# A change to a kernel

A Trainium2 kernel in raw Bass. Each change is traced through the code before it is run; then its result is given, and at the end why.

## The inputs

From the reference program:

~~~python
kernel_name = 'mk_hybrid_d2_jaxref_r8_969c8b'
~~~

The reference program's inputs, by name, type and shape:

~~~text
L0_attn_a_x: float32 [16, 256, 128]
L0_attn_a_w_aq: float32 [128, 8, 128]
L0_attn_a_w_ak: float32 [128, 8, 128]
L0_attn_a_w_av: float32 [128, 8, 128]
L0_attn_a_w_ao: float32 [8, 128, 128]
L0_attn_b_W_qkv: float32 [128, 3072]
L0_attn_b_b_qkv: float32 [3072]
L0_attn_b_W_out: float32 [1024, 128]
L0_attn_b_b_out: float32 [128]
L0_ffn_ln1_w: float32 [128]
L0_ffn_ln1_b: float32 [128]
L0_ffn_w_qkv: float32 [128, 384]
L0_ffn_w_proj: float32 [128, 128]
L0_ffn_ln2_w: float32 [128]
L0_ffn_ln2_b: float32 [128]
L0_ffn_gate_w: float32 [128, 8]
L0_ffn_gate_b: float32 [8]
L0_ffn_w1: float32 [8, 128, 512]
L0_ffn_w2: float32 [8, 512, 128]
L1_attn_a_Wq: float32 [128, 128]
L1_attn_a_bq: float32 [128]
L1_attn_a_Wk: float32 [128, 128]
L1_attn_a_bk: float32 [128]
L1_attn_a_Wv: float32 [128, 128]
L1_attn_a_bv: float32 [128]
L1_attn_a_Wo: float32 [128, 128]
L1_attn_a_bo: float32 [128]
L1_attn_a_scale: float32 [1]
L1_attn_b_ln1_g: float32 [128]
L1_attn_b_ln1_b: float32 [128]
L1_attn_b_in_proj_w: float32 [128, 512]
L1_attn_b_conv_w: float32 [256, 1, 4]
L1_attn_b_conv_b: float32 [256]
L1_attn_b_x_proj_w: float32 [256, 32]
L1_attn_b_dt_proj_w: float32 [16, 256]
L1_attn_b_dt_proj_b: float32 [256]
L1_attn_b_A_log: float32 [256, 16]
L1_attn_b_D_skip: float32 [256]
L1_attn_b_out_proj_w: float32 [256, 128]
L1_attn_b_ln2_g: float32 [128]
L1_attn_b_ln2_b: float32 [128]
L1_attn_b_q_w: float32 [128, 128]
L1_attn_b_k_w: float32 [128, 32]
L1_attn_b_v_w: float32 [128, 32]
L1_attn_b_o_w: float32 [128, 128]
L1_attn_b_ln3_g: float32 [128]
L1_attn_b_ln3_b: float32 [128]
L1_attn_b_w1: float32 [128, 512]
L1_attn_b_w2: float32 [512, 128]
L1_attn_b_w3: float32 [128, 512]
L1_ffn_Wq: float32 [128, 128]
L1_ffn_bq: float32 [128]
L1_ffn_Wk: float32 [128, 128]
L1_ffn_bk: float32 [128]
L1_ffn_Wv: float32 [128, 128]
L1_ffn_bv: float32 [128]
L1_ffn_Wo: float32 [128, 128]
L1_ffn_bo: float32 [128]
L1_ffn_ln1_g: float32 [128]
L1_ffn_ln1_b: float32 [128]
L1_ffn_ln2_g: float32 [128]
L1_ffn_ln2_b: float32 [128]
L1_ffn_gate_w: float32 [128, 8]
L1_ffn_gate_b: float32 [8]
L1_ffn_W1: float32 [8, 128, 512]
L1_ffn_b1: float32 [8, 512]
L1_ffn_W2: float32 [8, 512, 128]
L1_ffn_b2: float32 [8, 128]
~~~

## The kernel

This version passes the check below. Parts that the changes do not touch are left out, as marked.

~~~python
from contextlib import ExitStack
import concourse.bass as bass
from concourse import mybir
import numpy as np
F32 = mybir.dt.float32
BF16 = mybir.dt.bfloat16
F32R = mybir.dt.float32r
I32 = mybir.dt.int32
U32 = mybir.dt.uint32
ALU = mybir.AluOpType
ACT = mybir.ActivationFunctionType
AX = mybir.AxisListType
P = 128
SEQS, L, D = 16, 256, 128
TILES = SEQS * L // P
QT = L // P
TURNS = SEQS // 2
GT = 2 * QT
GN = GT * P
# ... lines 20 to 22 left out
    def __init__(self, sem, per=1, lead=0):
        self.sem = sem
        self.per, self.lead = per, lead
    def at(self, i, k=1):
        return i * self.per + (k + self.lead)
class Chain:
    def __init__(self, eng, own, i):
        self.eng, self.own, self.i, self.n = eng, own, i, 0
# ... lines 31 to 33 left out
    def settle(self):
        self.eng.wait_ge(self.own.sem, self.own.at(self.i, self.n))
# ... lines 36 to 39 left out
def allocator(nc, ctx, prefix):
# ... lines 41 to 45 left out
    def sb(name, shape, dt=F32):
        return ctx.enter_context(nc.sbuf_tensor(prefix + name, shape, dt))
    def ps(name, shape=(P, 512), dt=F32):
        return ctx.enter_context(nc.psum_tensor(prefix + name, list(shape), dt))
    def sig(name, per=1, lead=0):
        sem = nc.alloc_semaphore(prefix + name)
        held.append(sem)
        return Signal(sem, per, lead)
    return sb, ps, sig
def per_feature(t, k=0):
    return t[:, k:k + 1]
class Norm:
    def __init__(self, sb, sig, name, tiles=GT, per=1):
# ... lines 59 to 65 left out
    def statistics(self, dve, chain, hold, src):
# ... lines 67 to 69 left out
        dve.sem_inc(hold, 1)
# ... lines 71 to 74 left out
    def apply(self, dve, chain, i, s, src, dst):
        dve.wait_ge(self.rstd_ready.sem, self.rstd_ready.at(i, s + 1))
        for t in range(self.tiles):
            chain.step(dve.tensor_scalar(dst(t), src(t), self.mv[:, t, 0:1], self.rstd[:, t:t + 1],
                                         ALU.subtract, ALU.mult))
    def on_vector(self, dve, chain, hold, i, src, dst):
        self.statistics(dve, chain, hold, src)
        self.apply(dve, chain, i, 0, src, dst)
    def on_pool(self, pool, core, i, s=0):
# ... lines 84 to 87 left out
def await_(eng, signal, count):
    if count > 0:
        eng.wait_ge(signal.sem, count)
def small_attention(nc, core, name, *, src, norms, affine, w, q_scale, bq=None, bk=None, bv=None,
                    rope=None, causal=False, finish, out_norm=None, prefetch=None):
    H, DH = 16, 8
    SLOTS = 16
    UNITS = 16
    SENDS = 16 * 5
    ZEROED = (4, 3)
    SRC = core.X if src == "X" else core.Y
    DST = core.X if finish == "X_plus" else core.Y
    keeps = finish in ("y_plus", "y_norm")
# ... lines 101 to 109 stand in the diff
            plan = {3: "mt1", 4: "v", 5: "n0", 6: "n1", 7: "h", 9: "qk", 10: "on", 11: "mt0", 13: "out"}
        ahead = {"h": 3, "qk": 3, "qq": 3, "kk": 3, "v": 2, "mt0": 1, "mt1": 0, "n0": -1, "n1": -1, "on": -1,
                 "out": -1}
        ROUNDS = range(-3, SEQS + 1)
# ... lines 114 to 116 left out
        turn_of, place = {}, 0
        for r in ROUNDS:
            for u in range(SLOTS):
                key = due(r, u)
                if key[0]:
                    turn_of[key] = place
# ... lines 123 to 131 left out
        hT = sb("hT", [P, L])
# ... lines 133 to 137 left out
        Vp = sb("Vp", [P, 3, QT, H, 32])
# ... lines 139 to 143 left out
        rden = sb("rden", [P, QT, H])
        on = sb("on", [P, QT, D])
        onT = sb("onT", [P, L])
        fin = sb("fin", [P, QT, D]) if finish == "y_norm" else None
        ostats = sb("ostats", [P, QT, 6])
        omv = sb("omv", [P, QT, 2])
        ove = sb("ove", [P, QT])
# ... lines 151 to 157 stand in the diff
        scored, maxed = sig("scored", 16), sig("maxed", 16)
        max_parted = sig("max_parted", 2)
        turned, exped = sig("turned", UNITS), sig("exped", UNITS)
        masked = sig("masked", UNITS)
# ... lines 162 to 173 left out
            return P if causal and qt == 0 else L
        def normed_tile(n, t):
            if norms == 2:
                return hn[:, t, :]
# ... lines 178 to 183 stand in the diff
            def step(self, ins):
                ins.then_inc(self.ended.sem, 1)
                self.n += 1
            def settle(self):
                self.eng.wait_ge(self.ended.sem, self.n)
        @block.sync
        def _(sp):
            if prefetch:
                prefetch(sp)
            def store(n):
# ... lines 194 to 196 left out
                for part in range(2):
                    sp.dma_start(core.bounce[n % 2, 0, part].rearrange("b r c -> r b c"),
                                 parts[:, part, 0].bitcast(F32)[:, None].to_broadcast([P, 2, L]))\
                        .then_inc(stored.sem, 16)
                    sp.dma_start(core.bounce[n % 2, 1, :, part].rearrange("a r c -> r a c"),
                                 parts[:, part, 1].bitcast(F32)[:, None].to_broadcast([P, 2, L]))\
# ... lines 203 to 236 left out
        def _(pool):
            own = Steps(pool, pool_step)
            def normalise(n):
# ... lines 240 to 242 left out
                await_(pool, f_made, turn_of["h", n - 1] + 1 if n else 0)
# ... lines 244 to 264 left out
            def advance(n):
                if finish == "X_plus":
                    pool.wait_ge(normed.sem, normed.at(n))
                    pool.tensor_tensor(out=stream(core.X, n), in0=stream(core.X, n),
                                       in1=w["bo"][:, None, :].to_broadcast([P, QT, D]), op=ALU.add)\
                        .then_inc(advanced.sem, 1)
                elif finish == "y_norm":
                    await_(pool, f_made, turn_of["h", n] + 1)
                    pool.tensor_tensor(out=stream(core.Y, n), in0=stream(core.Y, n),
                                       in1=out_norm[1][:, None, :].to_broadcast([P, QT, D]), op=ALU.add)\
                        .then_inc(advanced.sem, 1)
# ... lines 276 to 287 stand in the diff
                pool.tensor_tensor(out=parts[:, 1], in0=full[:], in1=parts[:, 0], op=ALU.subtract)\
                    .then_inc(parted.sem, 1)
            def part_max(n, jp):
                pool.wait_ge(maxed.sem, maxed.at(n, 8 * jp + 8))
                await_(pool, f_made, turn_of[f"mt{jp}", n - 1] + 1 if n else 0)
# ... lines 293 to 306 left out
            def hide(r, first, last):
                for u in range(first, last):
                    if causal and inside(r):
                        jp, kt, m = u // 8, u // 4 % 2, u % 4
                        block_ = probT[jp][:, kt, m, :, tile(kt)]
                        pool.wait_ge(exped.sem, exped.at(r, u + 1))
# ... lines 313 to 345 left out
        def _(act):
            def ones(b):
                act.wait_ge(zeroed[b].sem, 1)
                for hp in range(2):
                    act.activation(K[64:68, b, hp].rearrange("p l i q -> p l (i q)"),
                                   core.pick[64:68, :, None].to_broadcast([4, 2, 4 * L]), ACT.Copy)\
                        .then_inc(zeroed[b].sem, 1)
            if rope and not isinstance(q_scale, float):
                for x in (w["q"], w["qr"], bq[0], bq[1]):
                    act.activation(x, x, ACT.Copy, scale=q_scale).then_inc(scaled.sem, 1)
            def given(n, x):
                act.wait_ge(f_made.sem, turn_of[x, n] + 1)
# ... lines 358 to 371 stand in the diff
                        given(n, x)
                        jp = int(x[2])
# ... lines 374 to 384 stand in the diff
                        act.wait_ge(weighed.sem, weighed.at(n, jp + 1))
                        await_(act, f_made, turn_of["n1", n - 1] + 1 if n else 0)
                        act.activation(oT[:, 2 * jp:2 * jp + 2, :], O[:].rearrange("p (j q) -> p j q", j=2), ACT.Copy)\
                            .then_inc(oT_copied.sem, 1)
            for r in ROUNDS:
                for u in range(SLOTS):
                    if inside(r):
                        jp, kt, m = u // 8, u // 4 % 2, u % 4
                        q0 = first_query(kt)
# ... lines 394 to 400 stand in the diff
        def _(dve):
            own = Steps(dve, dve_step)
            def statistics(n):
                for t in range(QT):
# ... lines 405 to 414 left out
                await_(dve, max_parted, max_parted.at(n - 1, jp + 1))
                dve.tensor_reduce(out=rowmax[:, jp, qt, 2 * pair:2 * pair + 2],
                                  in_=S[a % 2][:].rearrange("p (j k) -> p j k", j=2)[:, :, 0:keys(qt)],
                                  op=ALU.max, axis=AX.X, negate=True).then_inc(maxed.sem, 1)
# ... lines 419 to 431 stand in the diff
                        dve.wait_ge(f_made.sem, turn_of[x, n] + 1)
                        await_(dve, parted, parted.at(n - 1))
                        if bias is not None and n == 0:
                            dve.wait_ge(scaled.sem, 4)
                        for m in range(2):
                            got = F[:, m * L:(m + 1) * L]
                            if bias is not None:
                                ins = dve.scalar_tensor_tensor(out=rt[:, int(k), m, :], in0=got, scalar=bias[m],
                                                               in1=rope[m], op0=ALU.add, op1=ALU.mult)
                            else:
# ... lines 442 to 448 stand in the diff
                        dst = Vp[:, n % 3, :, :, 0:DH]
                        got = F[:, 0:L].rearrange("p (t h d) -> p t h d", t=QT, h=H)
# ... lines 451 to 459 stand in the diff
                        dve.wait_ge(f_made.sem, turn_of[x, n] + 1)
                        await_(dve, f_made, turn_of["on", n - 1] + 1 if n else 0)
                        own.step(dve.reciprocal(rden[:, t, :], nat[:, :, DH]))
# ... lines 463 to 484 stand in the diff
                for t in range(QT):
                    own.step(dve.bn_aggr(omv[:, t, :], ostats[:, t, :]))
                own.settle()
# ... lines 488 to 512 left out
            own.step(dve.memset(Vp[:, 0:2, :, :, DH:32], 0.0))
            own.step(dve.memset(Vp[:, 2:3], 0.0))
            own.settle()
            own.step(dve.memset(Vp[:, :, :, :, DH:DH + 1], 1.0))
            own.settle()
            dve.sem_inc(cleared.sem, 1)
# ... lines 519 to 525 left out
                    if u == 2 and out_norm and inside(r - 2):
                        finish_norm(r - 2)
            if out_norm:
                finish_norm(SEQS - 1)
# ... lines 530 to 544 stand in the diff
                    both = {"qk": ("q", "k"), "qq": ("q", "qr"), "kk": ("k", "kr")}[x]
                    for m in range(2):
                        ins = pe.matmul(F[:, m * L:(m + 1) * L], w[both[m]], hT[:], start=True, stop=True)
                elif x == "v":
                    claim(x, n)
                    for t in range(QT):
                        ins = pe.matmul(F[:, tile(t)], hT[:, tile(t)], w["v"], start=True, stop=True)
                elif x in ("mt0", "mt1"):
# ... lines 553 to 555 left out
                    for t in range(QT):
                        ins = pe.matmul(F[:, tile(t)], maxparts[:, jp, t], core.ident16[:], start=True, stop=True)
                elif x in ("n0", "n1"):
                    t = int(x[1])
                    pe.wait_ge(oT_copied.sem, oT_copied.at(n, 2))
                    claim(x, n)
# ... lines 562 to 571 stand in the diff
                ins.then_inc(f_made.sem, 1)
            def score(n, a):
                jp, qt, pair = a // 8, a // 4 % 2, a % 4
                if a % 8 == 0:
# ... lines 576 to 578 left out
                if causal:
                    pe.matmul(out[:, :, tile(qt)], core.ident16[:], core.causal16[:, None, :].to_broadcast([P, 2, P]),
# ... lines 581 to 583 left out
                                skip_group_check=causal)
                ins.then_inc(scored.sem, 1)
            def turn(n, u):
                jp, kt, m = u // 8, u // 4 % 2, u % 4
# ... lines 588 to 595 stand in the diff
                ins.then_inc(turned.sem, 1)
            def weigh(n, jp, j2):
                pe.wait_ge(exped.sem, exped.at(n, 8 * jp + 8))
                if n == 0 and jp == 0 and j2 == 0:
# ... lines 600 to 604 left out
                for kt in range(QT):
                    q0 = first_query(kt)
                    for g in range(4):
                        ins = pe.matmul(O[32 * g:32 * g + 32, j2 * L + q0:(j2 + 1) * L],
                                        Vp[:, n % 3, kt, 4 * (2 * jp + j2) + g, :],
                                        probT[jp][:, kt, 2 * j2 + g // 2, g % 2, q0:L],
# ... lines 611 to 625 left out
def wide_attention(nc, core, name, *, heads_per_step, w, w_loaded, rope=None, bq=None, bk=None, bv=None,
                   q_scale=1.0, slopes=None, bo=None, prefetch=None):
    STEPS = 8
    AHEAD = 2
    HS = heads_per_step
    DH = P // HS
    SLOTS = 4
    US = 2 * HS
    UNITS = STEPS * US
# ... lines 635 to 643 left out
    for w_ in range(UNITS):
# ... lines 645 to 650 left out
    with ExitStack() as ctx:
        sb, ps, sig = allocator(nc, ctx, name)
        F = [ps("F0"), ps("F1")]
        S = [ps("S0"), ps("S1")]
        T = ps("T")
        O = [ps("O0"), ps("O1")]
        Z = None if merged else ps("Z")
        raw = sb("raw", [P, GT, D])
        yn = sb("yn", [P, GT, D])
        hT = sb("hT", [P, GN])
# ... lines 661 to 683 left out
        ready = {x: sig("ready_" + x, STEPS, 1) if rope else taken[x] for x in "qk"}
        k_zeroed = sig("k_zeroed")
        scored = sig("scored", UNITS, SLOTS * US)
        maxed = sig("maxed", UNITS, 2)
# ... lines 688 to 690 left out
        exped = sig("exped", UNITS, 4)
        inverted = sig("inverted", UNITS)
        divided = sig("divided", UNITS)
        turned = sig("turned", UNITS, 4)
        turn_copied = sig("turn_copied", UNITS, 4)
        pv_done = sig("pv_done", UNITS, SLOTS * US)
# ... lines 697 to 701 left out
        def bank(x, m):
            return F[[(y, n % STEPS if y in "qkv" else n) for y, n in uses]
                     .index((x, m % STEPS if x in "qkv" else m)) % 2]
        def turns(eng, turn):
            turn(0, True, False)
            with eng.Fori(1, TURNS - 1) as i:
# ... lines 708 to 718 left out
        def _(pool):
# ... lines 720 to 725 left out
            if rope:
                for x in "qk":
                    pool.sem_inc(ready[x].sem, ready[x].lead)
            def rotate(i, x, m):
                n = "qk".index(x)
                pool.wait_ge(taken[x].sem, taken[x].at(i, m + 1))
                pool.wait_ge(scored.sem, scored.at(i, (m + 1 - SLOTS) * US))
                dst = qT[:, m % SLOTS, :] if x == "q" else kT[:, m % SLOTS, 0, :]
                pool.tensor_tensor(out=dst, in0=rt[:, n, 0, :], in1=rt[:, n, 1, :], op=ALU.add)\
                    .then_inc(ready[x].sem, 1)
            def turn(i, first, last):
                for w_ in range(UNITS):
                    if rope:
                        for x, m in projections(w_, last):
                            if x in "qk":
# ... lines 741 to 744 left out
                    for n, (a, b) in enumerate(parts):
                        ins = pool.tensor_tensor(out=prob[:, w_ % 4, a:b], in0=prob[:, w_ % 4, a:b],
                                                 in1=rden[:, w_ % 4, n:n + 1].to_broadcast([P, b - a]), op=ALU.mult)
                    ins.then_inc(divided.sem, 1)
            ln.on_pool(pool, core, 0)
            if rope:
                for x, m in head:
                    if x in "qk":
# ... lines 753 to 755 left out
        def _(act):
            for g in (taken["h"], exped, oT_copied, yT_copied, o_copied) + (() if rope else (taken["k"],)) \
                    + ((taken["v"],) if bv is None else ()):
                act.sem_inc(g.sem, g.lead)
            if HS == 2:
                act.wait_ge(k_zeroed.sem, 1)
            def front_h(i, s):
                act.wait_ge(made["h"].sem, made["h"].at(i, s + 1))
                act.activation(hT[:], bank("h", 1)[:], ACT.Copy).then_inc(taken["h"].sem, 1)
            def evacuate(i, x, m):
                if x == "k" and not rope:
                    act.wait_ge(made["k"].sem, made["k"].at(i, m + 1))
                    act.wait_ge(scored.sem, scored.at(i, (m + 1 - SLOTS) * US))
                    for j in range(HS):
                        rows = slice(j * DH, (j + 1) * DH)
                        ins = act.activation(kT[rows, m % SLOTS, j, :], bank("k", m)[rows, :], ACT.Identity,
                                             bias=bk[rows, m % STEPS:m % STEPS + 1])
                    ins.then_inc(taken["k"].sem, 1)
                if x == "v" and bv is None:
                    act.wait_ge(made["v"].sem, made["v"].at(i, m + 1))
                    act.wait_ge(pv_done.sem, pv_done.at(i, (m + 1 - SLOTS) * US))
                    act.activation(V[:, m % SLOTS], bank("v", m)[:].rearrange("p (t d) -> p t d", t=GT),
                                   ACT.Copy).then_inc(taken["v"].sem, 1)
            def exponentials(i, w_):
                act.wait_ge(maxed.sem, maxed.at(i, w_ + 1))
                act.wait_ge(turned.sem, turned.at(i, w_ - 3))
                for n, (a, b) in enumerate(parts):
                    ins = act.activation(prob[:, w_ % 4, a:b], biased[:, w_ % 2, a:b], ACT.Exp, scale=-1.0,
                                         bias=nmax[:, w_ % 4, n:n + 1], accum_out=total[:, w_ % 4, n:n + 1])
                ins.then_inc(exped.sem, 1)
            def copy_out(i, w_):
                m = (w_ - LAG - 2) // US
                if (w_ - LAG - 2) % US == US - 1:
                    act.wait_ge(pv_done.sem, pv_done.at(i, (m + 1) * US))
                    act.wait_ge(projected.sem, projected.at(i, m - 1))
                    act.activation(oT[:, m % 2, :], O[m % 2][:], ACT.Copy).then_inc(oT_copied.sem, 1)
            def copy_y(i, s):
                act.wait_ge(projected.sem, projected.at(i, (s + 1) * STEPS))
                act.activation(yT[:], Z[:], ACT.Copy).then_inc(yT_copied.sem, 1)
            def copy_sum(i, s, q):
                act.wait_ge(pv_done.sem, pv_done.at(i, (s + 1) * UNITS - 1 + q))
                act.activation(yT[:, q * L:(q + 1) * L], O[q][:, 0:L], ACT.Copy).then_inc(o_copied.sem, 1)
                if q == 1:
                    act.wait_ge(o_copied.sem, o_copied.at(i, 2 * s + 2))
                    act.sem_inc(yT_copied.sem, 1)
            def copy_turned(i, w_):
                act.wait_ge(turned.sem, turned.at(i, w_ + 1))
                act.wait_ge(pv_done.sem, pv_done.at(i, w_ - 3))
                act.activation(probT[:, w_ % 4, :], T[:, 0:WIDE], ACT.Copy).then_inc(turn_copied.sem, 1)
            def turn(i, first, last):
                for w_ in range(UNITS):
# ... lines 807 to 819 left out
            if slopes:
                for h in range(len(slopes)):
                    act.activation(added[:, h, :], core.distance, ACT.Copy, scale=slopes[h]).then_inc(added_made.sem, 1)
            front_h(0, 0)
            if merged:
                for b in range(2):
                    act.wait_ge(wvo_made.sem, b + 1)
                    act.activation(wvo[:, 4 * b:4 * b + 4, :], O[b][:].rearrange("p (h m) -> p h m", h=4), ACT.Copy)\
# ... lines 828 to 831 left out
            if merged:
                for w_ in range(UNITS, UNITS + LAG):
# ... lines 834 to 836 left out
            else:
                for w_ in range(UNITS, UNITS + LAG + 2):
# ... lines 839 to 841 left out
        def _(dve):
            if HS == 2:
                dve.memset(kT[:], 0.0).then_inc(k_zeroed.sem, 1)
            for g in (taken["q"], taken["out"], turn_copied, maxed) + ((taken["k"],) if rope else ()) \
                    + ((taken["v"],) if bv is not None else ()):
                dve.sem_inc(g.sem, g.lead)
# ... lines 848 to 857 left out
            def front_apply(i, s):
# ... lines 859 to 861 left out
                dve.sem_inc(normed.sem, 1)
            def evacuate(i, x, m):
                if rope and x in "qk":
                    n = "qk".index(x)
                    cos, sin = rope[n]
                    psum = bank(x, m)[:].rearrange("p (s q) -> p s q", s=2)
                    dve.wait_ge(made[x].sem, made[x].at(i, m + 1))
                    dve.wait_ge(ready[x].sem, ready[x].at(i, m))
                    dve.tensor_tensor(out=rt[:, n, 0, :].rearrange("p (s q) -> p s q", s=2), in0=psum,
                                      in1=cos[:, None, :].to_broadcast([P, 2, L]), op=ALU.mult)
                    for lo, hi in ((0, P // 2), (P // 2, 0)):
                        ins = dve.tensor_tensor(
                            out=rt[lo:lo + P // 2, n, 1, :].rearrange("p (s q) -> p s q", s=2),
                            in0=psum[hi:hi + P // 2],
                            in1=sin[hi:hi + P // 2, None, :].to_broadcast([P // 2, 2, L]), op=ALU.mult)
                    ins.then_inc(taken[x].sem, 1)
                elif x == "q":
                    dve.wait_ge(made["q"].sem, made["q"].at(i, m + 1))
                    dve.wait_ge(scored.sem, scored.at(i, (m + 1 - SLOTS) * US))
                    dve.tensor_scalar(qT[:, m % SLOTS, :], bank("q", m)[:], bq[:, m % STEPS:m % STEPS + 1], q_scale,
                                      ALU.add, ALU.mult).then_inc(taken["q"].sem, 1)
                elif x == "v" and bv is not None:
# ... lines 884 to 886 left out
                    dve.tensor_tensor(out=V[:, m % SLOTS], in0=bank("v", m)[:].rearrange("p (t d) -> p t d", t=GT),
                                      in1=bv[:, None, cols].to_broadcast([P, GT, P]),
                                      op=ALU.add).then_inc(taken["v"].sem, 1)
            def maximum(i, w_):
                dve.wait_ge(scored.sem, scored.at(i, w_ + 1))
                dve.wait_ge(exped.sem, exped.at(i, w_ - 1))
                dve.sem_inc(hold, 1)
# ... lines 894 to 899 left out
            def invert(i, w_):
                dve.wait_ge(exped.sem, exped.at(i, w_ + 1))
                dve.reciprocal(rden[:, w_ % 4, :], total[:, w_ % 4, :]).then_inc(inverted.sem, 1)
            def copy_turned(i, w_):
                dve.wait_ge(turned.sem, turned.at(i, w_ + 1))
                dve.wait_ge(pv_done.sem, pv_done.at(i, w_ - 3))
                dve.tensor_copy(probT[:, w_ % 4, :], T[:, 0:WIDE]).then_inc(turn_copied.sem, 1)
            def tail(i, s):
                got = bank("out", -1)[:].rearrange("p (t d) -> p t d", t=GT)
                onto = core.X[:, bass.ds(i * GT + s * GT, GT), :]
                dve.wait_ge(made["out"].sem, made["out"].at(i, s + 1))
                if bo is None:
                    dve.tensor_tensor(out=onto, in0=got, in1=onto, op=ALU.add).then_inc(taken["out"].sem, 1)
                    return
                dve.tensor_tensor(out=fin[:], in0=got, in1=bo[:, None, :].to_broadcast([P, GT, D]),
                                  op=ALU.add).then_inc(taken["out"].sem, 1)
                dve.wait_ge(taken["out"].sem, taken["out"].at(i, s + 1))
                dve.tensor_tensor(out=onto, in0=fin[:], in1=onto, op=ALU.add).then_inc(streamed.sem, 1)
                dve.wait_ge(streamed.sem, streamed.at(i, s + 1))
                dve.sem_inc(hold, 1)
            def turn(i, first, last):
                for w_ in range(UNITS):
# ... lines 922 to 940 left out
            invert(TURNS - 1, UNITS - 1)
            if not merged:
                for w_ in range(UNITS, UNITS + LAG):
# ... lines 944 to 946 left out
        def _(pe):
            for g in (scored, turned, pv_done, projected):
                pe.sem_inc(g.sem, g.lead)
# ... lines 950 to 958 left out
            def front_h(i, s):
                pe.wait_ge(normed.sem, normed.at(i, s + 1))
                claim(i - 1 + s, "h", 1)
                for t in range(GT):
                    ins = pe.transpose(bank("h", 1)[:, t * P:(t + 1) * P], yn[:, t, :], core.ident[:])
                ins.then_inc(made["h"].sem, 1)
            def project(i, x, m):
# ... lines 966 to 969 left out
                if x == "v":
                    for t in range(GT):
                        ins = pe.matmul(bank("v", m)[:, t * P:(t + 1) * P], hT[:, t * P:(t + 1) * P],
                                        wvo[:, m % STEPS, :] if merged else w["v"][:, cols], start=True, stop=True)
                else:
                    ins = pe.matmul(bank(x, m)[:], w[x][:, cols], hT[:], start=True, stop=True)
# ... lines 976 to 978 left out
            def score(i, w_):
                m, s, j = unit(w_)
                if w_ % US == 0:
                    for x in "qk":
# ... lines 983 to 988 left out
            def turn_unit(i, w_):
                pe.wait_ge(divided.sem, divided.at(i, w_ + 1))
                pe.wait_ge(turn_copied.sem, turn_copied.at(i, w_))
                for n in range(3):
                    ins = pe.transpose(T[:, n * P:(n + 1) * P], prob[:, w_ % 4, n * P:(n + 1) * P], core.ident[:])
                ins.then_inc(turned.sem, 1)
            def weigh(i, w_):
# ... lines 996 to 1010 left out
                for t in range(QT):
                    for h in range(HS):
                        u = w_ - HS + 1 + h
                        out = O[m % 2][h * DH:(h + 1) * DH, s * L + t * P:(s + 1) * L]
                        ins = pe.matmul(out, V[:, m % SLOTS, s * QT + t, h * DH:(h + 1) * DH],
# ... lines 1016 to 1026 left out
            def tail(i, s):
# ... lines 1028 to 1033 left out
                for t in range(GT):
                    ins = pe.transpose(bank("out", -1)[:, t * P:(t + 1) * P], yT[:, t * P:(t + 1) * P], core.ident[:])
                ins.then_inc(made["out"].sem, 1)
            def turn(i, first, last):
                for w_ in range(UNITS):
# ... lines 1039 to 1062 left out
            for w_ in range(UNITS, UNITS + LAG + 3):
                if w_ - LAG < UNITS:
                    turn_unit(TURNS - 1, w_ - LAG)
                if w_ - LAG - 1 < UNITS and (w_ - LAG) % HS == 0:
# ... lines 1067 to 1070 left out
def experts(nc, core, name, *, affine, normed_in, w_loaded, gate, gate_b, act_fn, top, b1=None, b2=None,
# ... lines 1072 to 1075 left out
    W = D + 2
    RING = 4
    with ExitStack() as ctx:
        sb, ps, sig = allocator(nc, ctx, name)
        F = [ps("F0"), ps("F1")]
        LB, RB = ps("L"), ps("R")
        H = [ps("H0"), ps("H1")]
        YB = [ps("Y0"), ps("Y1")]
        rows = sb("rows", [P, top, 2, GT, W])
        hT = sb("hT", [P, 2, GN])
# ... lines 1086 to 1096 left out
        before = sb("before", [P, E])
# ... lines 1098 to 1113 left out
        got = sb("got", [P, RING, W])
# ... lines 1115 to 1159 left out
        def _(sp):
            if prefetch:
                prefetch(sp)
            if b2 is not None:
                sp.dma_start(b2_all[:], b2.rearrange("(o e) d -> o e d", o=1).to_broadcast([P, E, D])).then_inc(b2_in.sem, 16)
# ... lines 1165 to 1167 left out
            for j in range(NT):
# ... lines 1169 to 1172 left out
                sp.dma_start(got[:, j % RING, :], core.routed[bass.ds(first, P), :]).then_inc(fetched[j % RING].sem, 16)
# ... lines 1174 to 1181 left out
        def _(pool):
# ... lines 1183 to 1207 left out
            for j in range(NT):
# ... lines 1209 to 1212 left out
                if j % 4 == 1 and j // 4 < GROUPS:
# ... lines 1214 to 1217 left out
                    if out_norm:
                        pool.wait_ge(pool_step.sem, steps)
                        pool.tensor_tensor(out=group(core.X, g), in0=group(core.X, g),
                                           in1=out_norm[1][:, None, :].to_broadcast([P, GT, D]), op=ALU.add)\
# ... lines 1222 to 1224 left out
                    pool.sem_inc(streamed.sem, 1)
# ... lines 1226 to 1231 left out
        def _(act):
            for g in range(GROUPS):
                if not normed_in:
                    await_(act, rows_sent[g % 2], sent_before(g))
                    for k in range(top):
                        act.activation(rows[:, k, g % 2, :, 0:D], group(core.Y, g), ACT.Copy).then_inc(copied.sem, 1)
                act.wait_ge(h_made.sem, g + 1)
                await_(act, logit_made, g - 1)
                if affine:
                    act.activation(hT[:, g % 2], F[g % 2][:], ACT.Identity, scale=affine[0], bias=affine[1])\
                        .then_inc(h_taken.sem, 1)
                else:
                    act.activation(hT[:, g % 2], F[g % 2][:], ACT.Copy).then_inc(h_taken.sem, 1)
                if top == 2:
                    act.wait_ge(shifted.sem, g + 1)
                    act.activation(pr[:], lg[:], ACT.Exp).then_inc(softened.sem, 1)
            def features(j):
                act.wait_ge(x_made.sem, j + 1)
                await_(act, hid_made, j - 1)
                if affine:
                    act.activation(xT[:, j % 2], F[j % 2][:, 0:P], ACT.Identity, scale=affine[0], bias=affine[1])\
                        .then_inc(x_taken.sem, 1)
                else:
                    act.activation(xT[:, j % 2], F[j % 2][:, 0:P], ACT.Copy).then_inc(x_taken.sem, 1)
            def activate(j):
                act.wait_ge(hid_made.sem, j + 1)
                await_(act, y_made, j - 1)
                if b1 is None:
                    ins = act.activation(hidden[:, j % 2].rearrange("p f t -> p (f t)"), H[j % 2][:], act_fn)
                else:
                    act.wait_ge(w1_copied.sem, j + 1)
                    for f in range(FC):
                        ins = act.activation(hidden[:, j % 2, f], H[j % 2][:, f * P:(f + 1) * P], act_fn,
# ... lines 1265 to 1272 left out
        def _(dve):
# ... lines 1274 to 1283 left out
            def over(t, n):
                return t[:, :, None].to_broadcast([P, n, E])
            rank = core.rank[:, None, :].to_broadcast([P, GT, E])
            def choose(src, dst):
# ... lines 1288 to 1291 left out
                run(dve.tensor_tensor(out=dst, in0=rank, in1=over(top_v, GT), op=ALU.is_equal))
# ... lines 1293 to 1308 left out
            def route(g):
                dve.wait_ge(logit_made.sem, g + 1)
                dve.tensor_tensor(out=lg[:], in0=LB[:, 0:GT * E].rearrange("p (t e) -> p t e", t=GT),
                                  in1=gate_b[:, None, :].to_broadcast([P, GT, E]), op=ALU.add)\
# ... lines 1313 to 1331 left out
                dve.sem_inc(chosen.sem, 1)
# ... lines 1333 to 1337 left out
            def locate(g):
# ... lines 1339 to 1347 left out
                dve.sem_inc(rows_ready.sem, 1)
# ... lines 1349 to 1407 left out
            def give(j):
# ... lines 1409 to 1420 left out
                dve.tensor_scalar(y[:, j % RING], YB[j % 2][:, 0:D] if b2 is None else biased[:, j % 2],
                                  got[:, j % RING, D + 1:D + 2], None, ALU.mult).then_inc(y_taken.sem, 1)
# ... lines 1423 to 1445 left out
            def join(g):
                onto = group(core.X, g)
# ... lines 1448 to 1463 left out
            def finish(g):
# ... lines 1465 to 1475 left out
                dve.sem_inc(ended_group.sem, 1)
# ... lines 1477 to 1482 left out
        def _(pe):
# ... lines 1484 to 1515 left out
            def turn(j):
                pe.wait_ge(fetched[j % RING].sem, 16 * (j // RING + 1))
                await_(pe, x_taken, j - 1)
                pe.transpose(F[j % 2][:, 0:P], got[:, j % RING, 0:D], core.ident[:]).then_inc(x_made.sem, 1)
# ... lines 1520 to 1542 left out
def state_space(nc, core, name, *, affine, taps_from):
# ... lines 1544 to 1546 left out
    with ExitStack() as ctx:
        sb, ps, sig = allocator(nc, ctx, name)
        F = [ps("F0"), ps("F1")]
# ... lines 1550 to 1566 left out
        def bank(x, j):
            return F[place[x, j] % 2]
# ... lines 1569 to 1597 left out
        f_made = [sig("f_made0"), sig("f_made1")]
        f_taken = [sig("f_taken0"), sig("f_taken1")]
# ... lines 1600 to 1610 left out
        def made(eng, x, j):
            n = place[x, j]
            eng.wait_ge(f_made[n % 2].sem, n // 2 + 1)
        def taken(eng, x, j):
            n = place[x, j]
            eng.wait_ge(f_taken[n % 2].sem, n // 2 + 1)
        def made_sem(x, j):
            return f_made[place[x, j] % 2].sem
        def taken_sem(x, j):
            return f_taken[place[x, j] % 2].sem
# ... lines 1621 to 1715 left out
        def _(act):
            act.activation(A[:], core.a_log[:], ACT.Exp).then_inc(a_made.sem, 1)
            act.wait_ge(zeroed.sem, 3)
            def front(x, j):
# ... lines 1720 to 1733 left out
                elif x == "silu":
                    await_(act, gated, gated.at(j - 2, CT))
                    await_(act, du_made, du_made.at(j - 2, CT))
                    for c in range(CT):
# ... lines 1738 to 1741 left out
                        act.sem_inc(taken_sem(f"x{c}", j), 1)
                    for c in range(CT):
                        made(act, f"g{c}", j)
                        act.activation(sg[:, j % 2, c], bank(f"g{c}", j)[:], ACT.Silu).then_inc(activated.sem, 1)
                        act.wait_ge(activated.sem, activated.at(j, CT + c + 1))
                        act.sem_inc(taken_sem(f"g{c}", j), 1)
                elif x == "bc":
# ... lines 1749 to 1753 left out
                    act.activation(bc[:], bank("bc", j)[0:32, :], ACT.Copy).then_inc(taken_sem("bc", j), 1)
                elif x in ("abs0", "abs1"):
# ... lines 1756 to 1766 left out
                    act.sem_inc(taken_sem(x.replace("abs", "dt"), j), 1)
                elif x == "exp":
                    act.activation(lg[:], ab[:], ACT.Exp, scale=-1.0).then_inc(dt_exp.sem, 1)
# ... lines 1770 to 1788 left out
        def _(dve):
# ... lines 1790 to 1839 left out
            def add(j):
                made(dve, "out", j)
                onto = core.Y[:, j * GT:(j + 1) * GT, :]
# ... lines 1843 to 1862 left out
        def _(pe):
            def claim(x, j):
                n = place[x, j]
                await_(pe, f_taken[n % 2], n // 2)
# ... lines 1867 to 1929 left out
def gated_dense(nc, core, name, *, affine):
    FC = 4
    with ExitStack() as ctx:
        sb, ps, sig = allocator(nc, ctx, name)
# ... lines 1934 to 1937 left out
        hT = sb("hT", [P, GN])
# ... lines 1939 to 1960 left out
        def _(act):
            for g in (h_taken, first_taken):
                act.sem_inc(g.sem, g.lead)
            def front(i, s):
                act.wait_ge(h_made.sem, h_made.at(i, s + 1))
                act.activation(hT[:], TP[:], ACT.Identity, scale=affine[0], bias=affine[1]).then_inc(h_taken.sem, 1)
# ... lines 1967 to 1976 left out
        def _(dve):
            for g in (multiplied, out_taken):
                dve.sem_inc(g.sem, g.lead)
            def here(buf):
                return lambda t: buf[:, t, :]
            def front(i, s):
# ... lines 1983 to 1989 left out
                dve.sem_inc(normed.sem, 1)
            def turn(i, last):
# ... lines 1992 to 2005 left out
                dve.sem_inc(hold, 1)
# ... lines 2007 to 2045 left out
def load(nc, core, ctx, a):
    sb, ps, sig = allocator(nc, ctx, "core_")
    core.X = sb("X", [P, TILES, D])
    core.Y = sb("Y", [P, TILES, D])
    core.bounce = nc.dram_tensor("bounce", (2, 2, 2, 2, P, L), F32, kind="Internal").ap()
    core.c_rows = nc.dram_tensor("c_rows", (2, 16, 2 * L), F32, kind="Internal").ap()
    core.routed = nc.dram_tensor("routed", (8 * TILES * P, D + 2), F32, kind="Internal").ap()
    core.results = nc.dram_tensor("results", ((2 * TILES + 72) * P, D), F32, kind="Internal").ap()
    core.ident = sb("ident", [P, P])
    core.ones16 = sb("ones16", [P, P], BF16)
    core.earlier16 = sb("earlier16", [P, P], BF16)
    core.dispatch = sb("dispatch", [P, 8 + 8 + 2 + TILES + 72])
    core.regions, core.ones_e, core.lane = core.dispatch[:, 0:8], core.dispatch[:, 8:16], core.dispatch[:, 16:18]
    core.tile_starts, core.tile_index = core.dispatch[:, 18:18 + TILES], core.dispatch[:, 18 + TILES:]
    core.numbers = sb("numbers", [P, 2, TILES], U32)
    core.ident16 = sb("ident16", [P, P], BF16)
    core.causal16 = sb("causal16", [P, P], BF16)
    core.pick = sb("pick", [P, 2])
    core.minus_half = sb("minus_half", [P, GT])
    core.cols = sb("cols", [P, len(COLS)])
    core.rows = sb("rows", [P, len(ROWS), D])
    core.square = sb("square", [P, 16, D])
    core.small_rope = sb("small_rope", [P, 4, L])
    core.scale = sb("scale", [P, 1])
    core.rank = sb("rank", [P, 8])
    core.gates = sb("gates", [P, 2, 8])
    core.gate_b = sb("gate_b", [P, 2, 8])
    core.b1 = sb("b1", [P, 32])
    core.bqk = sb("bqk", [P, 2, 8])
    core.W1 = sb("W1", [P, 8, 512])
    core.W2 = sb("W2", [P, 8, 4, D])
    core.AW_all = sb("AW_all", [P, 4096])
    core.AW = {x: core.AW_all[:, 1024 * n:1024 * n + 1024] for n, x in enumerate("qkvo")}
    core.in_w = sb("in_w", [P, 512])
    core.out_w = sb("out_w", [P, 2, D])
    core.x_w = sb("x_w", [P, 2, 32])
    core.dt_w = sb("dt_w", [16, 256])
    core.conv_b = sb("conv_b", [P, 2])
    core.dt_b = sb("dt_b", [P, 2])
    core.d_skip = sb("d_skip", [P, 2])
    core.a_log = sb("a_log", [P, 2, 16])
    core.w13 = sb("w13", [P, 2, 512])
    core.w1, core.w3 = core.w13[:, 0], core.w13[:, 1]
    core.wide_rope = core.w13[:].rearrange("p a (b q) -> p (a b) q", b=2)
    core.bvb = core.w13[:].rearrange("p a f -> p (a f)")
    core.w2 = sb("w2", [P, 4, D])
    core.distance = core.w2[:].rearrange("p c d -> p (c d)")[:, 0:3 * P]
    core.aw_loaded = sig("aw_loaded", 0)
    core.moe_loaded = sig("moe_loaded", 0)
    core.first_loaded = sig("first_loaded", 0)
    core.loaded = sig("loaded", 0)
    core.late_loaded = sig("late_loaded", 0)
    core.rows_cleared = sig("rows_cleared", 0)
    y_cleared = sig("y_cleared", 0)
    built = sig("built", 0)
    with nc.Block() as block:
        @block.sync
        def _(sp):
# ... lines 2104 to 2107 left out
            for dst, src in (
# ... lines 2109 to 2122 left out
                sp.dma_start(dst, src).then_inc(core.loaded.sem, 16)
# ... lines 2124 to 2182 left out
    core = Core()
# ... lines 2184 to 2349 left out
~~~

## The check

Each version is built for the chip and then run in the instruction-level simulator with its race detector on. The run must end, and the outputs must be finite and agree with the reference within bounds. A version can fail by a data race, a semaphore race, a deadlock, NaN or inf, wrong values, a read of memory that it has not written, or a refusal by the build. The simulator fills memory that was never written with NaN and refuses most reads of bytes that still belong to an earlier tile.

## Change 1, to the kernel above

~~~diff
--- before.py
+++ after.py
@@ -101,9 +101,9 @@
     with ExitStack() as ctx:
         sb, ps, sig = allocator(nc, ctx, name)
         S = [ps("S0"), ps("S1")]
-        T = [ps(f"T{b}") for b in range(4)]
+        T = [ps(f"T{b}") for b in range(3)]
         O = ps("O")
-        F = ps("F")
+        banks = [ps("F0"), ps("F1")]
         if rope:
             plan = {3: "mt1", 4: "v", 5: "n0", 6: "n1", 7: "h", 9: "qq", 10: "kk", 11: "mt0", 12: "on", 14: "out"}
         else:
@@ -151,7 +151,7 @@
         orstd = sb("orstd", [P, QT])
         zeroed, cleared = [sig("zeroed0"), sig("zeroed1")], sig("cleared")
         var_ready, normed, advanced = sig("var_ready"), sig("normed"), sig("advanced")
-        f_made, f_taken = sig("f_made"), sig("f_taken")
+        f_made, f_taken = sig("f_made"), [sig("f_taken0"), sig("f_taken1")]
         parted, stored = sig("parted"), sig("stored", 64)
         sent = [[sig(f"sent{b}_{hp}", SENDS) for hp in range(2)] for b in range(2)]
         max_copied, max_sent = sig("max_copied", 2), [sig(f"max_sent{hp}", 16) for hp in range(2)]
@@ -178,6 +178,12 @@
             return core.Y[:, n * QT + t, :] if keeps else yn[:, t, :]
         def stream(buf, n):
             return buf[:, n * QT:(n + 1) * QT, :]
+        def bank(x, n):
+            return banks[turn_of[x, n] % 2]
+        def gone(x, n):
+            return f_taken[turn_of[x, n] % 2].sem
+        def out_of(eng, x, n):
+            eng.wait_ge(gone(x, n), turn_of[x, n] // 2 + 1)
         class Steps:
             def __init__(self, eng, ended):
                 self.eng, self.ended, self.n = eng, ended, 0
@@ -276,12 +282,12 @@
             def part(n):
                 if rope:
                     for x in range(2):
-                        pool.wait_ge(f_taken.sem, turn_of["qk"[x] * 2, n] + 1)
+                        out_of(pool, "qk"[x] * 2, n)
                         own.step(pool.tensor_tensor(out=full[:, x, :], in0=rt[:, x, 0, :], in1=rt[:, x, 1, :],
                                                     op=ALU.add))
                     own.settle()
                 else:
-                    pool.wait_ge(f_taken.sem, turn_of["qk", n] + 1)
+                    out_of(pool, "qk", n)
                 await_(pool, stored, stored.at(n - 1, 64))
                 own.step(pool.tensor_copy(parts[:, 0], full[:]))
                 own.settle()
@@ -358,14 +364,15 @@
             def after_slot(r, u):
                 x, n = due(r, u)
                 if x:
+                    F = bank(x, n)
                     if x == "h":
                         given(n, x)
                         await_(act, f_made, turn_of["v", n - 1] + 1 if n else 0)
                         if affine:
                             act.activation(hT[:], F[:, 0:L], ACT.Identity, scale=affine[0], bias=affine[1])\
-                                .then_inc(f_taken.sem, 1)
+                                .then_inc(gone(x, n), 1)
                         else:
-                            act.activation(hT[:], F[:, 0:L], ACT.Copy).then_inc(f_taken.sem, 1)
+                            act.activation(hT[:], F[:, 0:L], ACT.Copy).then_inc(gone(x, n), 1)
                         if n < 2:
                             ones(n)
                     elif x in ("mt0", "mt1"):
@@ -374,11 +381,11 @@
                         await_(act, max_sent[jp], max_sent[jp].at(n, 0))
                         act.activation(maxT[:, jp, :], F[0:16, 0:L], ACT.Copy).then_inc(max_copied.sem, 1)
                         act.wait_ge(max_copied.sem, max_copied.at(n, jp + 1))
-                        act.sem_inc(f_taken.sem, 1)
+                        act.sem_inc(gone(x, n), 1)
                     elif x == "on":
                         given(n, x)
                         await_(act, f_made, turn_of["out", n - 1] + 1 if n else 0)
-                        act.activation(onT[:], F[:, 0:L], ACT.Copy).then_inc(f_taken.sem, 1)
+                        act.activation(onT[:], F[:, 0:L], ACT.Copy).then_inc(gone(x, n), 1)
                 for jp, at in ((1, 3), (0, 13)):
                     n = r - jp
                     if u == at and inside(n):
@@ -394,7 +401,7 @@
                         act.wait_ge(turned.sem, turned.at(r, u + 1))
                         await_(act, weighed, weighed.at(r - 1, jp + 1))
                         act.activation(probT[jp][:, kt, m, :, q0:L],
-                                       T[u % 4][:].rearrange("p (j q) -> p j q", j=2)[:, :, q0:L], ACT.Exp)\
+                                       T[(r * UNITS + u) % 3][:].rearrange("p (j q) -> p j q", j=2)[:, :, q0:L], ACT.Exp)\
                             .then_inc(exped.sem, 1)
                     after_slot(r, u)
         @block.vector
@@ -419,13 +426,14 @@
             def after_slot(r, u):
                 x, n = due(r, u)
                 if x:
+                    F = bank(x, n)
                     if x == "qk":
                         dve.wait_ge(f_made.sem, turn_of[x, n] + 1)
                         await_(dve, parted, parted.at(n - 1))
                         dve.tensor_scalar(full[:, 0, :], F[:, 0:L], bq if bq is not None else 0.0, q_scale, ALU.add,
                                           ALU.mult)
                         dve.tensor_scalar(full[:, 1, :], F[:, L:2 * L], bk if bk is not None else 0.0, None,
-                                          ALU.add).then_inc(f_taken.sem, 1)
+                                          ALU.add).then_inc(gone(x, n), 1)
                     elif x in ("qq", "kk"):
                         k = x == "kk"
                         bias = bk if k else bq
@@ -442,7 +450,7 @@
                                 ins = dve.scalar_tensor_tensor(out=rt[:, int(k), m, :], in0=got,
                                                                scalar=1.0 if k else q_scale, in1=rope[m],
                                                                op0=ALU.mult, op1=ALU.mult)
-                        ins.then_inc(f_taken.sem, 1)
+                        ins.then_inc(gone(x, n), 1)
                     elif x == "v":
                         dve.wait_ge(f_made.sem, turn_of[x, n] + 1)
                         await_(dve, weighed, weighed.at(n - 3, 2))
@@ -451,9 +459,9 @@
                         if bv is not None:
                             dve.tensor_tensor(out=dst, in0=got,
                                               in1=bv[:].rearrange("p (h d) -> p h d", h=H)[:, None]
-                                              .to_broadcast([P, QT, H, DH]), op=ALU.add).then_inc(f_taken.sem, 1)
+                                              .to_broadcast([P, QT, H, DH]), op=ALU.add).then_inc(gone(x, n), 1)
                         else:
-                            dve.tensor_copy(dst, got).then_inc(f_taken.sem, 1)
+                            dve.tensor_copy(dst, got).then_inc(gone(x, n), 1)
                     elif x in ("n0", "n1"):
                         t = int(x[1])
                         nat = F[:].rearrange("p (h c) -> p h c", h=H)
@@ -463,22 +471,22 @@
                         own.settle()
                         dve.tensor_tensor(out=on[:, t, :].rearrange("p (h d) -> p h d", h=H), in0=nat[:, :, 0:DH],
                                           in1=rden[:, t, :, None].to_broadcast([P, H, DH]), op=ALU.mult)\
-                            .then_inc(f_taken.sem, 1)
+                            .then_inc(gone(x, n), 1)
                     elif x == "out":
                         finish_out(n)
             def finish_out(n):
-                got = F[:, 0:L].rearrange("p (t d) -> p t d", t=QT)
+                got = bank("out", n)[:, 0:L].rearrange("p (t d) -> p t d", t=QT)
                 dve.wait_ge(f_made.sem, turn_of["out", n] + 1)
                 onto = stream(DST, n)
                 if finish != "y_norm":
                     await_(dve, normed, normed.at(n))
                     if finish == "X_plus":
                         dve.wait_ge(advanced.sem, advanced.at(n))
-                    dve.tensor_tensor(out=onto, in0=got, in1=onto, op=ALU.add).then_inc(f_taken.sem, 1)
+                    dve.tensor_tensor(out=onto, in0=got, in1=onto, op=ALU.add).then_inc(gone("out", n), 1)
                     return
                 dve.tensor_tensor(out=fin[:], in0=got, in1=w["bo"][:, None, :].to_broadcast([P, QT, D]),
-                                  op=ALU.add).then_inc(f_taken.sem, 1)
-                dve.wait_ge(f_taken.sem, turn_of["out", n] + 1)
+                                  op=ALU.add).then_inc(gone("out", n), 1)
+                out_of(dve, "out", n)
                 for t in range(QT):
                     own.step(dve.bn_stats(ostats[:, t, :], fin[:, t, :]))
                 own.settle()
@@ -530,15 +538,17 @@
         @block.tensor
         def _(pe):
             def claim(x, n):
-                await_(pe, f_taken, turn_of[x, n])
+                if turn_of[x, n] >= 2:
+                    pe.wait_ge(gone(x, n), turn_of[x, n] // 2)
             def piece(x, n):
+                F = bank(x, n)
                 if x == "h":
                     pe.wait_ge(normed.sem, normed.at(n))
                     claim(x, n)
                     for t in range(QT):
                         ins = pe.transpose(F[:, tile(t)], normed_tile(n, t), core.ident[:])
                 elif x == "qk" or x == "qq" or x == "kk":
-                    pe.wait_ge(f_taken.sem, turn_of["h", n] + 1)
+                    out_of(pe, "h", n)
                     claim(x, n)
                     if x == "qq" and n == 0 and bq is not None:
                         pe.wait_ge(scaled.sem, 4)
@@ -562,10 +572,13 @@
                     for j in range(4):
                         ins = pe.transpose(F[:, tile(j)], oT[:, j, tile(t)], core.ident[:])
                 elif x == "on":
+                    for t in range(QT):
+                        out_of(pe, f"n{t}", n)
                     claim(x, n)
                     for t in range(QT):
                         ins = pe.transpose(F[:, tile(t)], on[:, t, :], core.ident[:])
                 elif x == "out":
+                    out_of(pe, "on", n)
                     claim(x, n)
                     for t in range(QT):
                         ins = pe.matmul(F[:, tile(t)], onT[:, tile(t)], w["o"], start=True, stop=True)
@@ -588,8 +601,8 @@
                 q0 = first_query(kt)
                 if u % 8 == 0:
                     pe.wait_ge(max_sent[jp].sem, max_sent[jp].at(n, 16))
-                await_(pe, exped, exped.at(n, u - 3))
-                bank = T[u % 4]
+                await_(pe, exped, exped.at(n, u - 2))
+                bank = T[(n * UNITS + u) % 3]
                 for j2 in range(2):
                     ins = pe.matmul(bank[:, j2 * L + q0:(j2 + 1) * L], K[:, n % 2, jp, j2, m, tile(kt)],
                                     Q[:, n % 2, jp, m, q0:L], start=True, stop=True)
~~~

### Trace

1. Hunks in order.
 - PSUM: `T` goes from 4 tensors to 3, and `F` becomes `banks = [F0, F1]`.
 - `f_taken` becomes two signals. `f_made` stays single.
 - New helpers `bank`, `gone` and `out_of` are indexed by `turn_of[x, n] % 2` and `// 2`.
 - Pool `part`: its waits use `out_of`.
 - ACT: `F = bank(x, n)`, increments go to `gone`, and T is indexed `(r * UNITS + u) % 3`.
 - DVE: the same renaming for qk, qq/kk, v, n0/n1 and out. The self-wait in `finish_out` becomes `out_of`.
 - - PE: `claim` waits per bank, `piece` picks its bank, qk/qq/kk, on and out have explicit waits, and `turn` uses 3 banks with `exped.at(n, u - 2)`.

2. PSUM space. `ps` defaults to (P, 512) fp32, 2 KiB per partition, one bank. S0, S1, T0, T1, T2, O, F0, F1 make 8 banks, and the PSUM page gives 8 per partition. Before, it was 2+4+1+1 = 8. It fits exactly. One more semaphore is allocated; lines 41 to 45 hide how they are held, and a growth of one leaves little to suspect.

3. Turn numbers, non-rope. Round -3: h0=0, qk0=1. Round -2: v0=2, h1=3, qk1=4. Round -1: v1=5, h2=6, qk2=7, mt0(0)=8. Round 0: mt1(0)=9, v2=10, h3=11, qk3=12, mt0(1)=13. A middle round has 9 turns, so a given kind alternates banks. A rope round has 10, so a kind keeps its bank. Nothing in the helpers assumes either.

4. Is `claim` off by one? `if turn_of[x, n] >= 2: pe.wait_ge(gone(x, n), turn_of[x, n] // 2)`. Turn 2 waits bank 0 >= 1, which is turn 0's release. Turn 3 waits bank 1 >= 1, turn 1's release. Turn 13 waits bank 1 >= 6, and turns 1,3,5,7,9,11 are six releases. The count is exact.

5. Can different increments meet one wait on `f_taken[p]`? ACT and DVE both increment it. Turn k+2 is filled only after PE saw turn k released; its consumer waits `f_made >= k+3` before releasing. So the releases in one bank form a chain ACT/DVE to PE to the next consumer. `out_of` asks for k//2+1, met only by turn k's own release. `f_made` is incremented by PE alone, and the TensorE page states that matmuls complete in program order. No semaphore race.

6. What did the old total order supply silently? Formerly filling turn k implied every release through k-1; now it implies only the same-parity ones through k-2. Each PE operand has to be revisited.
 - qk/qq/kk read `hT`: `out_of(pe, "h", n)` is explicit.
 - v(n) reads `hT`, with no wait of its own. qk(n) is in round n-3 slot 9 and v(n) in round n-2 slot 4; PE has already waited for h(n) at qk(n). hT is overwritten by h(n+1) in slot 7 only after `turn_of["v", n]` is made. Covered.
 - on reads `on[:, t]`: both `out_of(pe, f"n{t}", n)` were added. This matters, since n0 and n1 have opposite parities.
 - out reads `onT`: `out_of(pe, "on", n)` was added. In the non-rope plan out is two turns after on, so claim covers it too; in rope they are adjacent turns and the explicit wait is the one that counts.
 - n0/n1 read `oT`: `oT_copied.at(n, 2)` remains.
 - mt0/mt1 read `maxparts`: the PE wait lies in lines 553 to 555. Its producer is Pool's `part_max`, which never released F, so the old F chain could not have supplied that order by itself.

7. `weigh` reads `Vp[:, n % 3]`, and its printed wait is only `exped`. Who orders DVE's v(n) copy before it? v(n) falls in round n-2 and weigh(n) no earlier than round n. For n=0: v0 is turn 2, and qk1 at turn 4 waits bank 0 >= 2, exactly v0's release, in round -2. For n=7, two later turns of PE are claimed in the same round (n0, n1). For n=15, v15 is in round 13 and n0/n1(12) follow at once. PE always passes a same-parity claim first. The order holds by transitivity.

8. The other direction: do consumers lose anything they drew from `f_made`?
 - `onT` is rewritten after out(n-1) is made.
 - - `on` and `rden` are rewritten after on(n-1) is made; on's fill is a PE read of `on`.
 - `oT` is rewritten after n1(n-1) is made.
 - `full`/`rt`: DVE waits `parted.at(n - 1)`.
 - `maxT`: ACT waits `max_sent`.
 - Vp: DVE waits `weighed.at(n - 3, 2)`.
 - hn/yn: Pool waits for h(n-1) made.
 These are all PE-read, DMA or Pool completions, none of them F releases. K and Q of parity n%2 are last used in round n-2, after parts(n) exist in round n-3, so the F chain never guarded them.

9. Pool `part`: non-rope waits qk(n)'s release, which sits on the second tensor_scalar in DVE's strict FIFO, as before. Rope waits qq and kk separately, each on its own parity count. `full` is complete in both.

10. `finish_out`, y_norm: the fin write increments `gone("out", n)` and `out_of(dve, "out", n)` waits turn//2+1. That count cannot be reached before this instruction finishes, since nothing later in the bank has been filled. The same-engine read is fenced.

11. T with three banks. PE uses `(n * UNITS + u) % 3`, ACT `(r * UNITS + u) % 3`; ACT's wait is `turned.at(r, u + 1)`, so n and r name the same sequence. Global unit g reuses the bank of g-3 and needs exped >= g-2. `exped.at(n, u - 2)` = 16n+u-2 = g-2. At n=0, u=0,1,2 give -2,-1,0, and `await_` skips them; u=3 waits 1 for bank 0. At n=1, u=0: bank 16%3=1, last held by g=13 (13%3=1), waits 14. Last, n=15, u=15: g=255, bank 0, waits 253, and unit 252 is in bank 0. Sequence boundaries are right because the index runs on. PE never writes a bank ACT still reads.

12. Can one bank fewer in T deadlock? turn(u) needs exp(u-3), which in ACT's order needs after_slot(u-4), which needs piece(u-4). PE's slot loop is in left-out lines 611 to 625. A hang would need PE to issue turn(u) before piece(u-4), a lead of four slots. The printed `exped` and `turned` waits do not show such a lead. weigh(n, 0) needs exped 8, which follows turns 0 to 7. The new F waits are weaker than the old total claim or look back at already issued pieces, so they add no cycle.

13. Names. `bank = T[...]` is local to `turn`, which does not call the helper; `piece` and `claim` are separate scopes. `finish_out` calls `bank("out", n)`, since it has no local F. `ACT.Copy` and the DVE ops read PSUM with the same shapes as before. Any use of `F` or `f_taken.sem` in the unprinted lines cannot be checked.

14. PSUM collisions: F0 and F1 are different banks, so PE filling one while ACT or DVE reads the other is allowed. Within one bank, claim orders the write after the read. The several start=True pieces in one bank never accumulate, so cleared bits cost nothing.

15. Weighing. No fault was found. The riskiest access is weigh's read of Vp, closed by the same-parity claim of a later piece, `pe.wait_ge(gone(x, n), turn_of[x, n] // 2)`. Next come onT in the rope plan, closed by `out_of(pe, "on", n)`, and T reuse, closed by `exped.at(n, u - 2)`. The remaining doubt is PE's unseen slot order. The forecast is a pass.

Verdict before the run: it passes the check (chance of passing: 88 in 100).

### Result

The version passed the check. It also gave the right result on a Trainium2 chip.

## Why change 1 passed

A near version failed with a data race:

~~~text
PsumBankConflict: PSUM bank conflict (core 0): PE WRITE(l0att0_T0) and the earlier Activation READ(l0att0_T0) both use PSUM bank 2, partitions 0-31, and nothing orders them: the earlier instruction is Activation instruction #502 and engine PE is only synchronized with Activation instructions through #499.
Prior Instruction I-3790 : ACT Activation wait:S[l0att0_turned]>=16 out=[dt.float32@l0att0_probT_set+3584:[[4096, 128], [1, 512]]] in=[dt.float32@l0att0_T0_set:[[512, 128], [1, 512]], 0, 1, 0] func=ActivationFunctionType.Exp  update:S[l0att0_exped]++1
[cut]
~~~

From that version to this one:

~~~diff
--- before.py
+++ after.py
@@ -402,5 +402,5 @@
                         await_(act, weighed, weighed.at(r - 1, jp + 1))
                         act.activation(probT[jp][:, kt, m, :, q0:L],
-                                       T[u % 3][:].rearrange("p (j q) -> p j q", j=2)[:, :, q0:L], ACT.Exp)\
+                                       T[(r * UNITS + u) % 3][:].rearrange("p (j q) -> p j q", j=2)[:, :, q0:L], ACT.Exp)\
                             .then_inc(exped.sem, 1)
                     after_slot(r, u)
@@ -573,8 +573,11 @@
                         ins = pe.transpose(F[:, tile(j)], oT[:, j, tile(t)], core.ident[:])
                 elif x == "on":
+                    for t in range(QT):
+                        out_of(pe, f"n{t}", n)
                     claim(x, n)
                     for t in range(QT):
                         ins = pe.transpose(F[:, tile(t)], on[:, t, :], core.ident[:])
                 elif x == "out":
+                    out_of(pe, "on", n)
                     claim(x, n)
                     for t in range(QT):
@@ -600,5 +603,5 @@
                     pe.wait_ge(max_sent[jp].sem, max_sent[jp].at(n, 16))
                 await_(pe, exped, exped.at(n, u - 2))
-                bank = T[u % 3]
+                bank = T[(n * UNITS + u) % 3]
                 for j2 in range(2):
                     ins = pe.matmul(bank[:, j2 * L + q0:(j2 + 1) * L], K[:, n % 2, jp, j2, m, tile(kt)],
~~~

The easiest place to break is the reuse of three T banks across a sequence boundary, because `UNITS` is 16 and 16 is not a multiple of 3. PE waits `exped.at(n, u - 2)`, which is 16n+u-2. That proves the Exp of the unit three earlier in the running count has finished, and nothing later. It is therefore enough only if a bank's previous user is at least three units back. `T[(n * UNITS + u) % 3]` on PE and `T[(r * UNITS + u) % 3]` on ACT make it so: unit 16 takes bank 1, last read by unit 13, and waits for 14.

The near version used `T[u % 3]`. Unit 15 and the next sequence's unit 0 both took T0, while PE waited for only 14 Exps. The message names that pair: the ACT Exp has `wait:S[l0att0_turned]>=16`, so it is unit 15, and it reads `l0att0_T0`. The PE write is likely unit 0 of sequence 1. The rule comes from the message and the PSUM page: two engines on one bank and quadrant must be ordered.

The added `out_of` waits on n0, n1 and on restore orders that the old single count gave. The near version lacked them too, but the message shown reports only T0, so no message shows their absence failing.

The trace in hindsight. The forecast was right. Step 11 decided it: it recounted unit 16 in bank 1 with a wait for 14, and unit 255 in bank 0 with a wait for 253.

Step 6 is false in part: "in the non-rope plan out is two turns after on, so claim covers it too". mt0 is ahead by 1, so rounds 15 and 16 have no mt0. There out follows on directly, in the other bank, so its claim does not cover on's release and `out_of(pe, "on", n)` is the wait that does.

Step 6 also understates the claims: filling turn k does not imply "only the same-parity ones through k-2". PE made the claim of turn k-1 first, so the other parity is released through k-3, and only turn k-1 is missing. The claims therefore always cover n0 before on, and they miss n1 only where on follows it directly, as in rounds 15 and 16.

Step 12 rested on PE's unprinted slot loop, step 13 on unprinted uses of `F`, and step 8 partly on unprinted sends into K and Q. The pass settles these for the simulated run, and the chip gave the right result too.

To carry over. When a ring of PSUM banks shrinks to a size that does not divide the units per sequence, check that both engines index it by the running unit count on which the semaphore wait is based. When one release counter is split per bank, recheck each read that relied on the old total order, including the last rounds where some turns drop out.
